# A change to a kernel

A Trainium2 kernel in Tile. Each change is traced through the code before it is run; then its result is given, and at the end why.

## The inputs

From the reference program:

~~~python
kernel_name = 'mk_perceiver_d1_seqx_r2_68bc5c'
~~~

The reference program's inputs, by name, type and shape:

~~~text
x: float32 [8, 64, 512]
ctx_1024: float32 [8, 1601, 512]
L0_xattn_W: float32 [512, 512]
L0_xattn_b: float32 [512]
L0_attn_wq: float32 [512, 1024]
L0_attn_wk: float32 [512, 1024]
L0_attn_wv: float32 [512, 1024]
L0_attn_wo: float32 [1024, 512]
L0_attn_proj: float32 [64, 64]
L0_attn_w1: float32 [512, 2048]
L0_attn_b1: float32 [2048]
L0_attn_w2: float32 [2048, 512]
L0_attn_b2: float32 [512]
L0_attn_g1: float32 [512]
L0_attn_beta1: float32 [512]
L0_attn_g2: float32 [512]
L0_attn_beta2: float32 [512]
L0_ffn_w_router: float32 [512, 8]
L0_ffn_w0: float32 [8, 512, 1024]
L0_ffn_w1: float32 [8, 512, 1024]
L0_ffn_wo: float32 [8, 1024, 512]
~~~

## The kernel

This version passes the check below. Parts that the changes do not touch are left out, as marked.

~~~python
from contextlib import ExitStack
import concourse.bass as bass
import concourse.tile as tile
from concourse import mybir
from concourse.masks import make_identity
from concourse._compat import with_exitstack
F32 = mybir.dt.float32
AF = mybir.ActivationFunctionType
ALU = mybir.AluOpType
AX = mybir.AxisListType
P = 128
B, S, D = 8, 64, 512
LK = 1601
NT = B * S // P
KC = D // P
GK = 512
NG = LK // GK
TAIL = LK - NG * GK - 1
SW = -(-LK // 4)
WIDTHS = [min(SW, LK - SW * g) for g in range(4)]
H, DH = 16, 64
FF = 2048
NE, FE = 8, 1024
NQ = 4
FQ = FE // NQ
R = P // NQ
REST = 3 * R
NI = B * S // P
COLS = 4 * KC + FF // P + KC * NE
HELD = 8
NBIG = 7
LN_EPS = 1e-5
RING = 12
AHEAD = 6
@with_exitstack
def perceiver_kernel(
    ctx: ExitStack,
    tc: tile.TileContext,
    x: bass.AP,
    context: bass.AP,
    context_t: bass.AP,
    context_tail: bass.AP,
    xw: bass.AP,
    xw_t: bass.AP,
    xb: bass.AP,
    wq: bass.AP,
    wk: bass.AP,
    wv: bass.AP,
    wo: bass.AP,
    proj: bass.AP,
    w1: bass.AP,
    w2: bass.AP,
    b2: bass.AP,
    columns: bass.AP,
    e_up: bass.AP,
    e_wo: bass.AP,
    out: bass.AP,
):
    nc = tc.nc
    const = ctx.enter_context(tc.tile_pool(name="const", bufs=1))
    resid = ctx.enter_context(tc.tile_pool(name="resid", bufs=1))
    ring = ctx.enter_context(tc.tile_pool(name="ring", bufs=RING))
    tails = ctx.enter_context(tc.tile_pool(name="tails", bufs=2))
    small = ctx.enter_context(tc.tile_pool(name="small", bufs=2))
    banks = ctx.enter_context(ExitStack())
    ps = banks.enter_context(tc.tile_pool(name="ps", bufs=4, space=bass.MemoryType.PSUM))
    dram = ctx.enter_context(tc.tile_pool(name="dram", bufs=1, space=bass.MemoryType.DRAM))
    mn_dram = dram.tile([B * S, D + NE], F32, name="mn_dram")
    def mm_bank(name):
        return ps.tile([P, 512], F32, tag="mm", name=name)
    def acc_bank(name):
        return ps.tile([P, 512], F32, tag="acc", name=name)
# ... lines 73 to 79 left out
    xs = resid.tile([P, NT, D], F32, name="xs")
    for t in range(0, NT, 2):
        nc.sync.dma_start(xs[:, t : t + 2, :], x[:, t : t + 2, :])
    moe = ctx.enter_context(tc.tile_pool(name="moe", bufs=1))
    mid = ctx.enter_context(ExitStack())
    xinp = mid.enter_context(tc.tile_pool(name="xinp", bufs=1))
    xin = xinp.tile([P, NT, D], F32, name="xin")
    la = mid.enter_context(tc.tile_pool(name="la", bufs=1))
    h_t = la.tile([P, KC, B * S], F32, name="h_t")
    v_sb = la.tile([P, NT, H * DH], F32, name="v_sb")
    xas = ctx.enter_context(ExitStack())
    xa = xas.enter_context(tc.tile_pool(name="xa", bufs=1))
    xa2 = xas.enter_context(tc.tile_pool(name="xa2", bufs=2))
    w_sb = xa.tile([P, KC, D], F32, tag="w", name="w_sb")
    nc.sync.dma_start(w_sb, xw)
    w_t = xa.tile([P, KC, D], F32, name="w_t")
    xb_bc = const.tile([P, D], F32, name="xb_bc")
    col = const.tile([P, COLS], F32, name="col")
    streamed, order, issued = {}, [], [0]
    held, freed = [], set()
    def stream(key, src):
        order.append((key, src))
    def stream_keys(t, g):
        if t < NT:
            for h in range(2):
                src = context_t[2 * t + h, D * SW * g : D * (SW * g + WIDTHS[g])]
                stream(("ctxT", t, g, h), src.rearrange("(p c k) -> p c k", p=P, c=KC))
    def stream_rows(t, g):
        for h in range(2):
            src = context[2 * t + h, g * GK : (g + 1) * GK, :]
            stream(("ctx", t, g, h), src.rearrange("(p c) d -> p c d", c=GK // P))
    stream_keys(0, 0)
    stream("xb", xb.partition_broadcast(P))
    for g in range(1, 4):
        stream_keys(0, g)
    stream("col", columns)
    for g in range(2):
        stream_keys(1, g)
    for t in range(NT):
        stream_rows(t, 0)
        if t == 0:
            stream("xw_t", xw_t)
        stream_keys(t + 1, 2)
        stream_rows(t, 1)
        stream_keys(t + 1, 3)
        stream_rows(t, 2)
        stream(("tail", t), context_tail[t])
        for g in range(2):
            stream_keys(t + 2, g)
        if t == NT - 2:
            for n in range(2):
                stream(("wv", n), wv[n])
    for n in range(2):
        stream(("wq", n), wq[n])
        stream(("wk", n), wk[n])
    for r in range(2):
        stream(("wo", r), wo[r])
    for n in range(FF // 512):
        stream(("w1", n), w1[n])
        stream(("w2", n), w2[n])
    for e in range(NE):
        for q in range(NQ):
            stream(("e_up", e, q), e_up[e, q])
            if q % 2:
                stream(("e_wo", e, q // 2), e_wo[e, q // 2])
    place = {key: i for i, (key, _) in enumerate(order)}
    places_of = {"xb": xb_bc, "col": col, "xw_t": w_t}
    def in_ring(key):
        return key[0] not in places_of and key not in places_of and key[0] != "tail"
    def issue_to(n):
        while issued[0] < min(n, len(order)):
            key, src = order[issued[0]]
            if in_ring(key) and len(held) >= RING:
                if held[0] not in freed:
                    return
                held.pop(0)
            if key in places_of:
                t_ = places_of[key]
                nc.sync.dma_start(t_, src)
            elif key[0] == "tail":
                t_ = tails.tile([P, 2, D], F32, tag="tail", name="_".join(str(k) for k in key))
                nc.sync.dma_start(t_, src)
            else:
                width = WIDTHS[key[2]] if key[0] == "ctxT" else 512
                t_ = ring.tile([P, 4, width], F32, tag="ring", name="_".join(str(k) for k in key))
                nc.sync.dma_start(t_, src)
                held.append(key)
            streamed[key] = t_
            issued[0] += 1
    def done(*keys):
        freed.update(keys)
    def need(*key):
        if key[0] not in ("ctxT", "ctx", "tail", "wv"):
            done(*[k for k in held if place[k] < place[key] - AHEAD + 1])
            issue_to(place[key] + 1 + AHEAD)
        else:
            issue_to(len(order))
        return streamed[key]
    ident = const.tile([P, P], F32, name="ident")
    make_identity(nc, ident)
    eps = const.tile([P, 1], F32, name="eps")
    nc.gpsimd.memset(eps, LN_EPS)
    warm0 = const.tile([P, 1], F32, name="warm0")
    nc.scalar.activation(warm0, eps, AF.Sqrt)
    b2_bc = const.tile([P, D], F32, name="b2_bc")
    g1_c, beta1_c, g2_c, beta2_c = (col[:, i * KC : (i + 1) * KC] for i in range(4))
    b1_c = col[:, 4 * KC : 4 * KC + FF // P]
    router = col[:, 4 * KC + FF // P :].rearrange("p (c e) -> p c e", c=KC)
    proj2 = const.tile([P, DH], F32, name="proj2")
    mask = const.tile([P, S], F32, name="mask")
    nc.gpsimd.memset(mask, 1.0)
    for h in range(2):
        nc.gpsimd.affine_select(
            out=mask[h * S : (h + 1) * S, :],
            in_=mask[h * S : (h + 1) * S, :],
# ... lines 195 to 200 left out
    enum = const.tile([P, NE], F32, name="enum")
    for e in range(NE):
        nc.gpsimd.memset(enum[:, e : e + 1], float(e))
    ones = const.tile([P, P], F32, name="ones")
    nc.gpsimd.memset(ones, 1.0)
    earlier = const.tile([P, P], F32, name="earlier")
    nc.gpsimd.affine_select(
        out=earlier,
        in_=ones,
# ... lines 210 to 215 left out
    slot = const.tile([P, P], F32, name="slot")
    nc.gpsimd.iota(
        slot, pattern=[[1, P]], base=1, channel_multiplier=0, allow_small_or_imprecise_dtypes=True
    )
    slot0 = const.tile([P, P], F32, name="slot0")
    nc.gpsimd.iota(
        slot0, pattern=[[1, P]], base=0, channel_multiplier=0, allow_small_or_imprecise_dtypes=True
    )
    token = const.tile([P, NT], F32, name="token")
    nc.gpsimd.iota(
        token, pattern=[[P, NT]], base=1, channel_multiplier=1, allow_small_or_imprecise_dtypes=True
    )
    spare = const.tile([P, 1], F32, name="spare")
    nc.gpsimd.iota(
        spare, pattern=[[0, 1]], base=B * S, channel_multiplier=1, allow_small_or_imprecise_dtypes=True
    )
    fold = const.tile([P, R], F32, name="fold")
    nc.gpsimd.tensor_tensor(fold, ident[:, 0:R], ident[:, R : 2 * R], ALU.add)
    for q in range(2, NQ):
        nc.gpsimd.tensor_tensor(fold, fold, ident[:, q * R : (q + 1) * R], ALU.add)
    named = const.tile([P, NT, 2], F32, name="named")
    nc.gpsimd.memset(named, 0.0)
    nc.gpsimd.tensor_copy(named[:, :, 0], token)
    number = const.tile([P, NE, NI - 1], F32, name="number")
    nc.gpsimd.iota(
        number,
        pattern=[[NI, NE], [1, NI - 1]],
# ... lines 243 to 246 left out
    which_e = const.tile([P, NE, NI - 1], F32, name="which_e")
    nc.gpsimd.iota(
        which_e,
        pattern=[[1, NE], [0, NI - 1]],
# ... lines 251 to 255 left out
    def evacuate(dst, src):
        turn[0] += 1
        if turn[0] % 2:
            nc.vector.tensor_copy(dst, src)
        else:
            nc.scalar.copy(dst, src)
    def layernorm(dst, src, name):
        mv = small.tile([P, NT, 2], F32, tag="mv", name=f"mv_{name}")
        for t in range(NT):
            st = small.tile([P, 6], F32, tag="st", name=f"st_{name}_{t}")
            nc.vector.bn_stats(st, src[:, t, :])
            nc.vector.bn_aggr(mv[:, t, :], st)
        std = small.tile([P, NT], F32, tag="std", name=f"std_{name}")
        nc.scalar.activation(std, mv[:, :, 1], AF.Sqrt, bias=eps)
        rstd = small.tile([P, NT], F32, tag="rstd", name=f"rstd_{name}")
# ... lines 271 to 275 left out
    def transposed(dst, src, name, scale=None, shift=None):
        for c in range(KC):
            bank = mm_bank(f"tr_{name}_{c}")
            for t in range(NT):
                nc.tensor.transpose(bank[:, t * P : (t + 1) * P], src[:, t, c * P : (c + 1) * P], ident)
            if scale is None:
                evacuate(dst[:, c, :], bank)
            else:
                nc.vector.tensor_scalar(
                    dst[:, c, :], bank, scale[:, c : c + 1], shift[:, c : c + 1], ALU.mult, ALU.add
                )
    def statistics(src, name):
        st = small.tile([P, 6], F32, tag="st", name=f"st_{name}")
        nc.vector.bn_stats(st, src)
        mv = small.tile([P, 2], F32, tag="mv1", name=f"mv_{name}")
        nc.vector.bn_aggr(mv, st)
        std = small.tile([P, 1], F32, tag="std1", name=f"std_{name}")
        nc.scalar.activation(std, mv[:, 1:2], AF.Sqrt, bias=eps)
        return mv, std
    def normalize(dst, src, mv, std, name):
        rstd = small.tile([P, 1], F32, tag="rstd1", name=f"rstd_{name}")
        nc.vector.reciprocal(rstd, std)
        nc.vector.tensor_scalar(dst, src, mv[:, 0:1], rstd, ALU.subtract, ALU.mult)
# ... lines 299 to 303 left out
    def turn_p(t):
        bank = mm_bank(f"tr_p_{t}")
        for c in range(KC):
            nc.tensor.transpose(bank[:, c * P : (c + 1) * P], pn[:, t, c * P : (c + 1) * P], ident)
        nc.scalar.copy(p_t[:, :, t * P : (t + 1) * P], bank.rearrange("p (c q) -> p c q", c=KC))
    pw_t = xa.tile([P, KC, B * S], F32, name="pw_t")
    def pw_half(half, hc):
        cols = slice(half * 2 * P, (half + 1) * 2 * P)
        bank = mm_bank(f"pw_{half}_{hc}")
        for oc in range(KC):
            nc.tensor.matmul(
                bank[:, : 2 * P],
                w_sb[:, oc, hc * P : (hc + 1) * P],
                p_t[:, oc, cols],
                start=(oc == 0),
                stop=(oc == KC - 1),
            )
        nc.scalar.copy(pw_t[:, hc, cols], bank[:, : 2 * P])
# ... lines 322 to 329 left out
    pw_half(0, 3)
    for hc in range(KC):
        pw_half(1, hc)
    pb = xa.tile([P, NT], F32, name="pb")
    for t in range(NT):
        prod = xa2.tile([P, D], F32, tag="tmp", name=f"pb_{t}")
        nc.vector.scalar_tensor_tensor(
            prod, pn[:, t, :], 1.0, xb_bc, ALU.mult, ALU.mult, accum_out=pb[:, t : t + 1]
        )
    nc.gpsimd.memset(v_sb[:, NT - 1, :], 0.0)
    zero = v_sb[:, NT - 1, :]
    table = dram.tile([P, NE * NI, 2], F32, name="table")
    def late_loads():
        nc.sync.dma_start(out[B * S :, :], zero[:, :D])
        nc.sync.dma_start(table.rearrange("p k two -> p (k two)"), zero[:, : NE * NI * 2])
        nc.sync.dma_start(b2_bc, b2.partition_broadcast(P))
        for r in range(2):
            nc.sync.dma_start(proj2[r * DH : (r + 1) * DH, :], proj)
    all_scores, all_rinv, all_et = {}, {}, {}
    def key_group(t, g):
        if t >= NT:
            return
        if g == 0:
            all_scores[t] = xa2.tile([P, LK], F32, tag="scores", name=f"scores_{t}")
        width = WIDTHS[g]
        sc = acc_bank(f"sc_{t}_{g}")
        keys = [need("ctxT", t, g, h) for h in range(2)]
        for c in range(KC):
            for h in range(2):
# ... lines 359 to 366 left out
        nc.scalar.activation(
            all_scores[t][:, g * SW : g * SW + width], sc[:, :width], AF.Identity, bias=pb[:, t : t + 1]
        )
        if g == 3:
            softmax(t)
    def softmax(t):
        scores = all_scores[t]
        negmax = small.tile([P, 1], F32, tag="negmax", name=f"negmax_{t}")
        nc.vector.tensor_reduce(negmax, scores, AX.X, ALU.max, negate=True)
        rowsum = small.tile([P, 1], F32, tag="rowsum", name=f"rowsum_{t}")
        nc.scalar.activation(scores, scores, AF.Exp, bias=negmax, accum_out=rowsum)
        all_rinv[t] = rowsum
    def turn_scores(t):
        scores = all_scores[t]
        rinv = small.tile([P, 1], F32, tag="rinv", name=f"rinv_{t}")
        nc.vector.reciprocal(rinv, all_rinv[t])
        all_rinv[t] = rinv
        e_t = all_et[t] = xa.tile([P, 4 * NG + 1, P], F32, tag="w", name=f"eT_{t}")
        for g in range(NG + 1):
            bank = mm_bank(f"et_{t}_{g}")
            if g < NG:
                for j in range(4):
                    k = g * GK + j * P
                    nc.tensor.transpose(bank[:, j * P : (j + 1) * P], scores[:, k : k + P], ident)
                nc.scalar.copy(e_t[:, 4 * g : 4 * g + 4, :].rearrange("p j q -> p (j q)"), bank)
            else:
                for h in range(2):
                    part = slice(h * S, (h + 1) * S)
                    nc.tensor.matmul(
                        bank[part, :S],
                        scores[part, NG * GK : NG * GK + TAIL],
                        ident[part, part],
                        start=True,
                        stop=True,
                    )
                nc.scalar.copy(e_t[:, 4 * NG, :S], bank[:, :S])
    all_av, all_xo = {}, {}
    def weigh(t, g):
        if g == 0:
            all_av[t] = acc_bank(f"av_{t}")
        av, e_t = all_av[t], all_et[t]
        rows = [need("ctx", t, g, h) for h in range(2)]
        for j in range(4):
            for h in range(2):
                nc.tensor.matmul(
                    av[h * S : (h + 1) * S, :],
                    e_t[:, 4 * g + j, h * S : (h + 1) * S],
                    rows[h][:, j, :],
                    start=(g == 0 and j == 0),
                    stop=False,
                )
        done(*[("ctx", t, g, h) for h in range(2)])
        if g == NG - 1:
            for h in range(2):
                nc.tensor.matmul(
                    av[h * S : (h + 1) * S, :],
                    e_t[h * S : (h + 1) * S, 4 * NG, :S],
                    need("tail", t)[h * S : (h + 1) * S, 0, :],
                    start=False,
                    stop=True,
                )
            av_sb = all_av[t] = xa2.tile([P, D], F32, tag="tmp", name=f"av_sb_{t}")
            nc.vector.scalar_tensor_tensor(
                av_sb, need("tail", t)[:, 1, :], all_scores[t][:, LK - 1 : LK], av, ALU.mult, ALU.add
            )
            nc.vector.tensor_scalar(av_sb, av_sb, all_rinv[t], None, ALU.mult)
    def turn_av(t):
        bank = mm_bank(f"avt_{t}")
        for c in range(KC):
            nc.tensor.transpose(bank[:, c * P : (c + 1) * P], all_av[t][:, c * P : (c + 1) * P], ident)
        av_t = all_av[t] = xa2.tile([P, KC, P], F32, tag="avT", name=f"avT_{t}")
        nc.vector.tensor_copy(av_t.rearrange("p c q -> p (c q)"), bank)
    def attended(t):
        o = all_xo[t] = acc_bank(f"xo_{t}")
        for c in range(KC):
            nc.tensor.matmul(o, all_av[t][:, c, :], w_t[:, c, :], start=(c == 0), stop=(c == KC - 1))
    hns = {}
    def add_and_normalize(t):
        o_sb = xa2.tile([P, D], F32, tag="tmp", name=f"o_sb_{t}")
        nc.vector.tensor_tensor(o_sb, all_xo[t], xb_bc, ALU.add)
        nc.vector.scalar_tensor_tensor(xs[:, t, :], o_sb, 0.0, xs[:, t, :], ALU.max, ALU.add)
        normalize(xin[:, t, :], xs[:, t, :], *statistics(xs[:, t, :], f"xin_{t}"), f"xin_{t}")
        hns[t] = xa2.tile([P, D], F32, tag="tmp", name=f"hn_{t}")
        normalize(hns[t], xin[:, t, :], *statistics(xin[:, t, :], f"h_{t}"), f"h_{t}")
    def turn_h(t):
# ... lines 452 to 454 left out
        for c in range(KC):
            nc.vector.tensor_scalar(
# ... lines 457 to 460 left out
                ALU.mult,
                ALU.add,
            )
    def values(t, n):
        wv_n = need("wv", n)
        bank = mm_bank(f"v_{n}_{t}")
        for c in range(KC):
            nc.tensor.matmul(
                bank, h_t[:, c, t * P : (t + 1) * P], wv_n[:, c, :], start=(c == 0), stop=(c == KC - 1)
            )
        nc.scalar.copy(v_sb[:, t, n * 512 : (n + 1) * 512], bank)
    router_c = const.tile([P, KC, NE], F32, name="router_c")
    def centre_router():
        bank = mm_bank("router_sums")
        for c in range(KC):
            nc.tensor.matmul(bank[:, :NE], ones, router[:, c, :], start=(c == 0), stop=(c == KC - 1))
        nc.vector.scalar_tensor_tensor(
            router_c,
            bank[:, None, :NE].to_broadcast([P, KC, NE]),
            -1.0 / D,
            router,
            ALU.mult,
            ALU.add,
        )
    for g in range(4):
# ... lines 486 to 525 left out
    la1 = las.enter_context(tc.tile_pool(name="la1", bufs=1))
    la2 = las.enter_context(tc.tile_pool(name="la2", bufs=2))
    if True:
        a_t = la1.tile([P, H * DH // P, B * S], F32, name="a_t")
        nj = H * DH // P
        lin, phi, qk_banks, masked, sums = {}, {}, {}, {}, {}
        def linear(j, which):
            w = need(which, j // 4)
            bank = mm_bank(f"{which}_{j}")
            for c in range(KC):
# ... lines 536 to 542 left out
            lin[which, j] = la2.tile([P, B * S], F32, tag=f"lin_{which}", name=f"lin_{which}_{j}")
            nc.scalar.copy(lin[which, j], bank)
        def features(j):
            pr = {which: acc_bank(f"pr_{which}_{j}") for which in ("wq", "wk")}
            for r in range(2):
                rows = slice(r * DH, (r + 1) * DH)
                for which, other in (("wq", r), ("wk", 1 - r)):
                    nc.tensor.matmul(
                        pr[which][other * DH : (other + 1) * DH, :],
                        proj2[rows, :],
                        lin[which, j][rows, :],
                        start=True,
                        stop=True,
                    )
            ex = {}
            for which in pr:
                ex[which] = la2.tile([P, B * S], F32, tag="ex", name=f"ex_{which}_{j}")
                nc.vector.tensor_scalar_min(ex[which], pr[which], 0.0)
                nc.scalar.activation(ex[which], ex[which], AF.Exp)
            for which in pr:
                phi[which, j] = la2.tile([P, B * S], F32, tag=f"phi_{which}", bufs=1, name=f"phi_{which}_{j}")
                nc.vector.scalar_tensor_tensor(phi[which, j], pr[which], 0.0, ex[which], ALU.max, ALU.add)
        def products(j):
            banks_ = [mm_bank(f"qk_{j}_{r}") for r in range(2)]
# ... lines 567 to 578 left out
            for r in range(2):
                m = masked[j, r] = la2.tile([P, NT, S], F32, tag="masked", name=f"masked_{j}_{r}")
# ... lines 581 to 586 left out
        def attend_j(j):
# ... lines 588 to 607 left out
            rden = la2.tile([P, 2, NT * S], F32, tag="rden", bufs=1, name=f"rden_{j}")
# ... lines 609 to 629 left out
        def output(t, js):
            if t not in wo_banks:
                wo_banks[t] = (mm_bank if t < 2 else acc_bank)(f"wo_{t}")
            for j in js:
                nc.tensor.matmul(
                    wo_banks[t],
                    a_t[:, j, t * P : (t + 1) * P],
                    wo_r[j // 4][:, j % 4, :],
                    start=(j == 0),
                    stop=(j == nj - 1),
                )
        features(nj - 1)
        warm2 = small.tile([P, 1], F32, tag="warm2", name="warm2")
# ... lines 643 to 653 left out
        def join(t):
            nc.vector.tensor_tensor(xin[:, t, :], wo_banks[t], xin[:, t, :], ALU.add)
            st = small.tile([P, 6], F32, tag="st", name=f"st_h2_{t}")
            nc.vector.bn_stats(st, xin[:, t, :])
            mv = small.tile([P, 2], F32, tag="mv_h2", name=f"mv_h2_{t}")
            nc.vector.bn_aggr(mv, st)
            std = small.tile([P, 1], F32, tag="std_h2", name=f"std_h2_{t}")
            nc.scalar.activation(std, mv[:, 1:2], AF.Sqrt, bias=eps)
            return mv, std
        def normal(t, mv, std):
            rstd = small.tile([P, 1], F32, tag="rstd1", name=f"rstd_h2_{t}")
            nc.vector.reciprocal(rstd, std)
            nc.vector.tensor_scalar(h2n[:, t, :], xin[:, t, :], mv[:, 0:1], rstd, ALU.subtract, ALU.mult)
# ... lines 667 to 696 left out
    mlp = mid.enter_context(tc.tile_pool(name="mlp", bufs=1))
    mlp2 = mid.enter_context(tc.tile_pool(name="mlp2", bufs=2))
    def hidden(f, tokens):
        w = need("w1", f // 4)
        if f not in hid_banks:
            hid_banks[f] = mm_bank(f"hid_{f}")
        for c in range(KC):
            nc.tensor.matmul(
                hid_banks[f][:, tokens],
                w[:, c, (f % 4) * P : (f % 4 + 1) * P],
                h2_t[:, c, tokens],
                start=(c == 0),
                stop=(c == KC - 1),
            )
# ... lines 711 to 718 left out
    def mlp_out(t, f, hid):
        nc.tensor.matmul(
            acc[t],
            hid[:, t * P : (t + 1) * P],
            need("w2", f // 4)[:, f % 4, :],
            start=(f == 0),
            stop=(f == FF // P - 1),
        )
    hids = []
    nf = FF // P
    for f in range(nf):
        hidden(f, slice(3 * P, 4 * P) if f < 2 else slice(0, 4 * P))
        hid = mlp2.tile([P, B * S], F32, tag="hid", bufs=HELD + 1, name=f"hid_sb_{f}")
# ... lines 732 to 736 left out
    warm = mlp.tile([P, 1], F32, name="warm")
    nc.scalar.activation(warm, eps, AF.Sqrt)
    mn = mlp.tile([P, NT, D + NE], F32, tag="mn", name="mn")
    full = [P, NT, NE]
    rank = moe.tile(full, F32, name="rank")
    spot = moe.tile([P, NT, 2], mybir.dt.uint32, name="spot")
    hot = moe.tile([P, NT, 2, NE], F32, name="hot")
    top = moe.tile([P, NT, NE], F32, name="top")
    chosen = moe.tile([P, NT, 2], F32, name="chosen")
    member = moe.tile(full, F32, name="member")
    members = moe.tile(full, F32, name="members")
    neg_mean = moe.tile([P, 1], F32, name="neg_mean")
    rstds = moe.tile([P, NT], F32, name="rstds")
    HD = D // 2
    def moments(t, st):
        mv = small.tile([P, 2], F32, tag="mv1", name=f"mv_m_{t}")
        nc.vector.bn_aggr(mv, st)
        rstd = rstds[:, t : t + 1]
        nc.scalar.activation(rstd, mv[:, 1:2], AF.Sqrt, bias=eps)
        nc.vector.reciprocal(rstd, rstd)
        return mv, rstd
    def finish(t):
        nc.vector.tensor_tensor(xs[:, t, :], acc[t], xs[:, t, :], ALU.add)
        st = small.tile([P, 6], F32, tag="st", name=f"st_m_{t}")
        nc.vector.bn_stats(st, xs[:, t, :])
        mv, rstd = moments(t, st)
        nc.vector.tensor_scalar(
            mn[:, t, :D], xs[:, t, :], mv[:, 0:1], rstd, ALU.subtract, ALU.mult
        )
        write(t)
    def write(t):
        nc.scalar.dma_start(mn_dram[t * P : (t + 1) * P, :D], mn[:, t, :D])
        nc.gpsimd.dma_start(out[t * P : (t + 1) * P, :], xs[:, t, :])
    def last_chunks(t, part):
        for f in part:
            mlp_out(t, nf - HELD + f, hids[nf - HELD + f])
    m_ts, m_banks, route_banks = {}, {}, {}
    def turn_m(t, chunks=range(KC)):
        bank = m_banks[t, chunks[0]] = mm_bank(f"tr_m_{t}_{chunks[0]}")
        for i, c in enumerate(chunks):
            nc.tensor.transpose(bank[:, i * P : (i + 1) * P], xs[:, t, c * P : (c + 1) * P], ident)
        n = len(chunks)
        m_t = mlp2.tile([P, n, P], F32, tag=f"mT{n}", name=f"m_t_{t}_{chunks[0]}")
        nc.scalar.copy(m_t.rearrange("p c q -> p (c q)"), bank[:, : n * P])
        for i, c in enumerate(chunks):
            m_ts[t, c] = m_t[:, i, :]
    def logits_of(t, chunks=range(KC)):
        if t not in route_banks:
            route_banks[t] = mm_bank(f"router_{t}")
        for c in chunks:
            nc.tensor.matmul(
                route_banks[t][:, :NE], m_ts[t, c], router_c[:, c, :], start=(c == 0), stop=(c == KC - 1)
            )
    wheres = {}
    def choose(t):
        logits = route_banks[t][:, :NE]
        nc.vector.max(out=top[:, t, :], in_=logits)
        where = wheres[t] = small.tile([P, NE], mybir.dt.uint32, tag="where", name=f"where_{t}")
        nc.vector.max_index(out=where, in_max=top[:, t, :], in_values=logits)
        nc.vector.tensor_tensor(
            hot[:, t, :, :],
            enum[:, None, :].to_broadcast([P, 2, NE]),
            where[:, :2, None].to_broadcast([P, 2, NE]),
            ALU.is_equal,
        )
        nc.vector.tensor_tensor(member[:, t, :], hot[:, t, 0, :], hot[:, t, 1, :], ALU.add)
    def count_tile(t):
        nc.vector.tensor_copy(chosen[:, t, :], wheres[t][:, :2])
        if t == 0:
            nc.vector.tensor_copy(members[:, 0, :], member[:, 0, :])
        else:
            nc.vector.tensor_tensor(members[:, t, :], members[:, t - 1, :], member[:, t, :], ALU.add)
    onehots = {}
    rank_banks = {}
    def rank_before(t):
        rank_banks[t] = mm_bank(f"rank_{t}")
        if t > 0:
            nc.tensor.matmul(rank_banks[t][:, :NE], ones, members[:, t - 1, :], start=True, stop=False)
    def rank_tile(t):
        bank = rank_banks[t]
        nc.tensor.matmul(bank[:, :NE], earlier, member[:, t, :], start=(t == 0), stop=True)
        onehots[t] = mlp2.tile([P, P], F32, tag="onehot", bufs=NT, name=f"onehot_{t}")
        nc.vector.tensor_scalar(
            onehots[t], slot0, bank[:, 0:1], member[:, t, 0:1], ALU.is_equal, ALU.mult
        )
        nc.vector.scalar_tensor_tensor(
            rank[:, t, :], bank[:, :NE], 1.0, member[:, t, :], ALU.add, ALU.mult
        )
    rows_done = [0]
    def first_rows(n):
        for i in range(rows_done[0], rows_done[0] + n):
            t, c = divmod(i, KC)
            nc.tensor.matmul(
                first_banks[c // 2][:, (c % 2) * P : (c % 2 + 1) * P],
                mn[:, t, c * P : (c + 1) * P],
                onehots[t],
                start=(t == 0 and c % 2 == 0),
                stop=(t == NT - 1),
                skip_group_check=True,
            )
        rows_done[0] += n
    def tabulate(t):
        r = small.tile([P, 2], F32, tag="r", name=f"r_{t}")
        for k in range(2):
            mine = small.tile([P, NE], F32, tag="which", name=f"mine_{t}_{k}")
# ... lines 842 to 844 left out
        over = small.tile([P, 2], F32, tag="over", name=f"over_{t}")
# ... lines 846 to 848 left out
        at = small.tile([P, 2], F32, tag="at", name=f"at_{t}")
# ... lines 850 to 882 left out
    def half_chunks(h, part):
        for f in part:
            f += nf - HELD
            nc.tensor.matmul(
                second_bank[:, :HD] if h else acc[t][:, :HD],
                hids[f][:, t * P : (t + 1) * P],
                need("w2", f // 4)[:, f % 4, halves[h]],
                start=(h == 1 and f == nf - HELD),
                stop=(f == nf - 1),
            )
    st = small.tile([P, 2, 6], F32, tag="st2", name="st_m_last")
# ... lines 894 to 928 left out
    xg_t0 = [moe.tile([P, 2, P], F32, name=f"xgT_first_{h}") for h in range(2)]
    for h, copy in enumerate([nc.scalar.copy, nc.vector.tensor_copy]):
        copy(xg_t0[h].rearrange("p c q -> p (c q)"), first_banks[h][:, : 2 * P])
    count = moe.tile([P, NE], F32, name="count")
# ... lines 933 to 936 left out
    e2 = moe.tile([P, NT], F32, name="e2")
# ... lines 938 to 940 left out
    r1 = moe.tile([P, NT], F32, name="r1")
# ... lines 942 to 946 left out
    hot2g = moe.tile(full, F32, name="hot2g")
# ... lines 948 to 950 left out
    late = moe.tile([P, NE, NI, 2], F32, name="late")
# ... lines 952 to 956 left out
    pse = ctx.enter_context(tc.tile_pool(name="pse", bufs=1, space=bass.MemoryType.PSUM))
    moe2 = ctx.enter_context(tc.tile_pool(name="moe2", bufs=2))
    if True:
        def side_bank(side, name):
            return pse.tile([P, 512], F32, tag=f"mm{side}", bufs=3 - side, name=name)
        def y_bank(side, name):
            return pse.tile([P, 512], F32, tag=f"y{side}", name=name)
        slots, fetched, turned = {}, {}, {}
        def places(who, n, kind):
            src = moe2.tile([P, n], mybir.dt.uint32, tag=f"src_{kind}", name=f"src_{kind}")
            nc.vector.tensor_scalar(src, who, 1.0, 0.0, ALU.subtract, ALU.max)
            none = moe2.tile([P, n], F32, tag=f"none_{kind}", name=f"none_{kind}")
            nc.vector.tensor_scalar(none, who, 0.0, None, ALU.is_equal)
            dst = moe2.tile([P, n], mybir.dt.uint32, tag=f"dst_{kind}", name=f"dst_{kind}")
            nc.vector.scalar_tensor_tensor(dst, none, spare, src, ALU.mult, ALU.add)
            return src, dst
        def fetch(key, n=P, tag="xg", bufs=4):
            tag = tag if n == P else "xg_part"
            xg = moe2.tile([P, D + NE], F32, tag=tag, bufs=bufs, name=f"xg_{key[0]}_{key[1]}")
# ... lines 976 to 986 left out
        def turn_tile(key, n=P):
# ... lines 988 to 995 left out
            xg_t = moe2.tile(
# ... lines 997 to 1004 left out
        def gated(side, bank, name):
            act = moe2.tile([P, FQ], F32, tag=f"act{side}", name=f"act_{name}")
            nc.scalar.activation(act, bank[:, :FQ], AF.Silu)
            hid = moe2.tile([P, FQ], F32, tag=f"mid{side}", name=f"mid_{name}")
            nc.vector.tensor_tensor(hid, bank[:, FQ:], act, ALU.mult)
            return hid
        def hidden_t(side, hid, name):
            bank = side_bank(side, f"ht_{name}")
            for j in range(2):
                nc.tensor.transpose(bank[:, j * P : (j + 1) * P], hid[:, j * P : (j + 1) * P], ident)
            h_t = moe2.tile([P, 2, P], F32, tag=f"hidT{side}", name=f"hidT_{name}")
            evacuate(h_t.rearrange("p j q -> p (j q)"), bank[:, : 2 * P])
            return h_t
        def add_rows(key, y, n, side):
            _, dst, gate = slots[key]
            y_sb = moe2.tile([P, D], F32, tag=f"ysb{side}", bufs=2 - side, name=f"y_sb_{key[0]}_{key[1]}")
# ... lines 1021 to 1030 left out
        def whole_tile(key, up_of, down_of, between=lambda k: None):
            nm = f"{key[0]}_{key[1]}"
            xg_t = turned[key]
            def up(q):
                bank = side_bank(0, f"up_{nm}_{q}")
                for c in range(KC):
                    nc.tensor.matmul(
                        bank, xg_t[c], up_of[q][:, c, :], start=(c == 0), stop=(c == KC - 1)
                    )
                return gated(0, bank, f"{nm}_{q}")
            def down(q, h_t):
                w = down_of[q // 2]
                for j in range(2):
                    nc.tensor.matmul(
                        y, h_t[:, j, :], w[:, 2 * (q % 2) + j, :], start=(q + j == 0), stop=(q + j == NQ)
                    )
# ... lines 1047 to 1063 left out
        def group(e, up_of, down_of):
# ... lines 1065 to 1069 left out
            for h in range(2):
# ... lines 1071 to 1080 left out
                act = moe2.tile([P, P], F32, tag="act1", name=f"act_{nm}_{h}")
                nc.scalar.activation(act, bank[:, :P], AF.Silu)
                hid.append(moe2.tile([P, P], F32, tag="mid1", name=f"mid_{nm}_{h}"))
                nc.vector.tensor_tensor(hid[h], bank[:, P : 2 * P], act, ALU.mult)
            h_t = {}
            def turn(j):
                bank = side_bank(1, f"ht_{nm}_1") if j else y_bank(1, f"ht_{nm}_0")
                nc.tensor.transpose(bank[:, :P], hid[j], ident)
                h_t[j] = moe2.tile([P, P], F32, tag="hidT1", name=f"hidT_{nm}_{j}")
                (nc.scalar.copy if j else nc.vector.tensor_copy)(h_t[j], bank[:, :P])
            sums = {}
            def down(j, n):
                if j == 0:
                    sums[n] = y_bank(1, f"yq_{nm}_1") if n else side_bank(1, f"yq_{nm}_0")
                for q in range(NQ):
                    nc.tensor.matmul(
                        sums[n][q * R : (q + 1) * R, : D // 2],
                        h_t[j][:, q * R : (q + 1) * R],
                        down_of[q // 2][:, 2 * (q % 2) + j, n * D // 2 : (n + 1) * D // 2],
                        start=(j == 0),
                        stop=(j == 1),
                    )
# ... lines 1103 to 1107 left out
            for n in range(2):
                down(1, n)
                parts.append(moe2.tile([P, D // 2], F32, tag="parts", name=f"parts_{nm}_{n}"))
# ... lines 1111 to 1117 left out
        def three_groups(e, up_of, down_of):
# ... lines 1119 to 1125 left out
            xg_t3 = moe2.tile([P, KC, REST], F32, tag="xgT_three", bufs=1, name=f"xgT3_{nm}")
# ... lines 1127 to 1141 left out
            def turn(g):
                bank = y_bank(1, f"ht_{nm}_{g}")
                for j in range(2):
                    nc.tensor.transpose(bank[:, j * P : (j + 1) * P], hid[g][:, j * P : (j + 1) * P], ident)
                h_t[g] = moe2.tile([P, 2, P], F32, tag="hidT3", name=f"hidT_{nm}_{g}")
                nc.vector.tensor_copy(h_t[g].rearrange("p j q -> p (j q)"), bank[:, : 2 * P])
            def down(g):
# ... lines 1149 to 1158 left out
                parts[g] = moe2.tile([P, D], F32, tag="parts3", name=f"parts_{nm}_{g}")
                nc.scalar.copy(parts[g], bank)
            def folded(g):
                nc.tensor.matmul(y[g * R : (g + 1) * R, :], fold, parts[g], start=True, stop=True)
# ... lines 1163 to 1176 left out
        if True:
            def late_places():
                src, dst = places(late[:, :, :, 0].rearrange("p e i -> p (e i)"), NE * NI, "late")
                for e in range(NE):
                    for i in range(2):
                        k = NI * e + i
                        slots[e, i] = (src[:, k : k + 1], dst[:, k : k + 1])
            few = moe.tile([P, NE], F32, name="few")
            more = moe.tile([P, NE, NI - 1], F32, name="more")
            nc.vector.tensor_scalar(more[:, :, 0], count, float(P + REST), None, ALU.is_gt)
            nc.vector.tensor_scalar(few, count, float(P), 2.0, ALU.is_gt, ALU.mult)
            over = moe.tile([P, NE], F32, name="over_few")
# ... lines 1189 to 1191 left out
            few_i = moe.tile([1, NE], mybir.dt.int32, name="few_i")
            nc.vector.tensor_copy(few_i, few[0:1, :])
            counted = "sums of comparisons of the experts' counts of tokens"
            def load_few():
                _, values = nc.values_load_multi_w_load_instructions(
                    few_i, min_val=0, max_val=2, skip_runtime_bounds_check_because=counted
                )
                return values
            nmore = NE * (NI - 1)
            flat = "p e i -> p (e i)"
            control = moe.tile([1, 2 + 2 * NBIG], mybir.dt.int32, name="control")
            def list_big(k):
                if k == 0:
# ... lines 1205 to 1207 left out
                    while step < nmore:
                        new = moe.tile([P, nmore], F32, name=f"sums_{step}")
# ... lines 1210 to 1216 left out
                    last = moe.tile([1, 1], F32, name="last")
# ... lines 1218 to 1220 left out
                else:
                    by_big = [P, NBIG, nmore]
                    picked = moe.tile(by_big, F32, name="picked")
# ... lines 1224 to 1232 left out
                    numbers = moe.tile([P, 2 * NBIG], F32, name="numbers")
                    for v, values in enumerate([number, which_e]):
                        found = moe.tile(by_big, F32, name=f"found_{v}")
# ... lines 1236 to 1238 left out
                        nc.vector.tensor_reduce(
                            numbers[:, v * NBIG : (v + 1) * NBIG], found, AX.X, ALU.add
                        )
                    nc.vector.tensor_copy(control[:, 1 : 1 + 2 * NBIG], numbers[0:1, :])
# ... lines 1243 to 1267 left out
            def read_big(j):
                pairs = moe2.tile([P, 2], F32, tag=f"pairs_{j > 0}", name=f"pairs_{j}")
                nc.sync.dma_start(pairs, table[:, bass.ds(listed["spots"][j], 1), :].rearrange("p o two -> p (o two)"))
                return pairs
            def fetch_big(j, pairs):
                slots["big", j] = places(pairs[:, 0:1], 1, f"big_{j > 0}")
                fetch(("big", j), P, f"xg_big_{j > 0}", 1)
            def gate_big(j):
                mine = moe2.tile([P, NE], F32, tag=f"mine_{j > 0}", name=f"mine_big_{j}")
                gate = moe2.tile([P, 1], F32, tag=f"gate_{j > 0}", name=f"gate_big_{j}")
# ... lines 1278 to 1288 left out
            def big_tile(j):
                key = ("big", j)
                tiles = {}
                for kind, parts in zip(("up", "wo"), last_weights):
                    tiles.update({(kind, i): part for i, part in enumerate(parts)})
                e = bass.ds(listed["experts"][j], 1)
                for q in range(NQ):
                    nc.sync.dma_start(tiles["up", q], e_up[e, q].rearrange("o p c n -> p (o c) n"))
# ... lines 1297 to 1308 left out
            few_of = []
            every = sorted(ordered | {mybir.EngineType.SP}, key=str)
            def few_tokens(e, up_of, down_of):
                with tc.If(few_of[e] == 1, label=f"three_{e}"):
                    three_groups(e, up_of, down_of)
                with tc.If(few_of[e] == 2):
                    group(e, up_of, down_of)
            def hint_ahead(e):
                with tc.block():
                    tc.mark_branch_hint_location("last_branches" if e == NE - 2 else f"three_{e}", "LikelyTaken", engines=every)
            def all_big(j):
                with tc.If(listed["big"] > j, label=f"big_{j}"):
                    if j + 1 < NBIG:
                        tc.mark_branch_hint_location(f"big_{j + 1}", "LikelyTaken", engines=every)
                    big_tile(j)
                    if j + 1 < NBIG:
                        all_big(j + 1)
            turned[0, 0] = [xg_t0[c // 2][:, c % 2, :] for c in range(KC)]
            for e in range(NE):
                def between(k, e=e):
# ... lines 1329 to 1340 left out
                    if e == 1 and k < 2:
                        list_big(k)
                up_of = [need("e_up", e, q) for q in range(NQ)]
                down_of = [need("e_wo", e, n) for n in range(2)]
                if e == NE - 1:
                    with tc.If(listed["any"] > 0, label="last_branches"):
# ... lines 1347 to 1364 left out
_INS = [
    "x",
    "ctx_1024",
    "ctx_T",
    "ctx_tail",
    "L0_xattn_W",
    "L0_xattn_W_T",
    "L0_xattn_b",
    "L0_attn_wq",
# ... lines 1374 to 1384 left out
_OUTS = [((B * S + P, D), "float32")]
def kernel(**inputs):
    import numpy as _np
    import concourse.bacc as _bacc
    import concourse.tile as _tile
    from concourse import mybir as _mybir
    from concourse.bass_utils import run_bass_kernel_spmd as _run
    nc = _bacc.Bacc("TRN2", target_bir_lowering=False, num_devices=1)
    order = _np.arange(NG * GK).reshape(NG, P, GK // P).transpose(0, 2, 1).reshape(-1)
    order = _np.concatenate([order, _np.arange(NG * GK, LK)])
    by_key = _np.asarray(inputs["ctx_1024"])[:, order, :]
    parts = []
    for g, width in enumerate(WIDTHS):
        part = by_key[:, SW * g : SW * g + width, :].reshape(B, width, KC, P)
        parts.append(part.transpose(0, 3, 2, 1).reshape(B, -1))
    inputs = dict(inputs)
    inputs["ctx_T"] = _np.concatenate(parts, axis=1)
    up = [
        _np.asarray(inputs[f"L0_ffn_w{i}"]).reshape(NE, KC, P, NQ, FQ).transpose(0, 3, 2, 1, 4)
        for i in range(2)
    ]
    inputs["L0_ffn_up"] = _np.concatenate(up, axis=-1)
    cols = [_np.asarray(inputs[f"L0_attn_{n}"]).reshape(-1, P).T for n in ("g1", "beta1", "g2", "beta2", "b1")]
    routed = _np.asarray(inputs["L0_ffn_w_router"]).reshape(KC, P, NE).transpose(1, 0, 2).reshape(P, -1)
    inputs["columns"] = _np.concatenate(cols + [routed], axis=1)
    by_head = _np.asarray(inputs["L0_attn_wk"]).reshape(D, H // 2, 2, DH)
    inputs["L0_attn_wk"] = by_head[:, :, ::-1, :].reshape(D, H * DH)
    inputs["L0_xattn_W_T"] = _np.asarray(inputs["L0_xattn_W"]).T
    tail = _np.asarray(inputs["ctx_1024"])[:, NG * GK :, :]
    last = _np.broadcast_to(tail[:, TAIL:, :], (B, TAIL, D))
    inputs["ctx_tail"] = _np.stack([tail[:, :TAIL, :], last], axis=2).reshape(NT, P, 2, D)
    inputs["x"] = _np.asarray(inputs["x"]).reshape(NT, P, D).transpose(1, 0, 2)
    def by_rows(w):
        w = _np.asarray(w)
        return w.reshape(-1, 4, P, w.shape[-1]).transpose(0, 2, 1, 3)
    def by_cols(w):
        return _np.asarray(w).reshape(KC, P, -1, 512).transpose(2, 1, 0, 3)
    for name in ("L0_xattn_W", "L0_xattn_W_T"):
        inputs[name] = by_rows(inputs[name])[0]
    for name in ("L0_attn_wq", "L0_attn_wk", "L0_attn_wv", "L0_attn_w1"):
        inputs[name] = by_cols(inputs[name])
    for name in ("L0_attn_wo", "L0_attn_w2"):
        inputs[name] = by_rows(inputs[name])
    inputs["L0_ffn_wo"] = by_rows(_np.asarray(inputs["L0_ffn_wo"]).reshape(NE * FE, D)).reshape(NE, 2, P, 4, D)
    arrays, args = {}, []
    for name in _INS:
        a = _np.ascontiguousarray(inputs[name])
        arrays[f"in_{name}_dram"] = a
        args.append(
            nc.dram_tensor(f"in_{name}_dram", a.shape, _mybir.dt.from_np(a.dtype), kind="ExternalInput").ap()
        )
    for i, (shape, dtype) in enumerate(_OUTS):
        dt = _mybir.dt.from_np(_np.dtype(dtype))
        args.append(nc.dram_tensor(f"out_{i}_dram", shape, dt, kind="ExternalOutput").ap())
    with _tile.TileContext(nc) as tc:
        perceiver_kernel(tc, *args)
    r = _run(nc, [arrays], core_ids=[0])
    return r.results[0]["out_0_dram"][: B * S].reshape(B, S, D)
~~~

## The check

Each version is built for the chip and then run in the instruction-level simulator with its race detector on. The run must end, and the outputs must be finite and agree with the reference within bounds. A version can fail by a data race, a semaphore race, a deadlock, NaN or inf, wrong values, a read of memory that it has not written, or a refusal by the build. The simulator fills memory that was never written with NaN and refuses most reads of bytes that still belong to an earlier tile. Tile gives a tile its slot at its first write; tiles of one tag take their slots in the order in which the code first writes them, while other ready work may be reordered; a deadlock over slots is found when the kernel is built.

## Change 1, to the kernel above

~~~diff
--- before.py
+++ after.py
@@ -40,6 +40,7 @@
     context: bass.AP,
     context_t: bass.AP,
     context_tail: bass.AP,
+    context_last: bass.AP,
     xw: bass.AP,
     xw_t: bass.AP,
     xb: bass.AP,
@@ -94,6 +95,11 @@
     nc.sync.dma_start(w_sb, xw)
     w_t = xa.tile([P, KC, D], F32, name="w_t")
     xb_bc = const.tile([P, D], F32, name="xb_bc")
+    half = H * DH // 2
+    xb_in = v_sb[0:1, 0, :D]
+    last_in = [v_sb[:, 2, :half], v_sb[:, 2, half:], v_sb[:, 3, half:], v_sb[:, 1, half:]]
+    for rows in last_in:
+        nc.gpsimd.memset(rows, 0.0)
     col = const.tile([P, COLS], F32, name="col")
     streamed, order, issued = {}, [], [0]
     held, freed = [], set()
@@ -109,9 +115,11 @@
             src = context[2 * t + h, g * GK : (g + 1) * GK, :]
             stream(("ctx", t, g, h), src.rearrange("(p c) d -> p c d", c=GK // P))
     stream_keys(0, 0)
-    stream("xb", xb.partition_broadcast(P))
+    stream("xb", xb.partition_broadcast(1))
     for g in range(1, 4):
         stream_keys(0, g)
+    for t in range(NT):
+        stream(("last", t), context_last[t])
     stream("col", columns)
     for g in range(2):
         stream_keys(1, g)
@@ -143,7 +151,8 @@
             if q % 2:
                 stream(("e_wo", e, q // 2), e_wo[e, q // 2])
     place = {key: i for i, (key, _) in enumerate(order)}
-    places_of = {"xb": xb_bc, "col": col, "xw_t": w_t}
+    places_of = {"xb": xb_in, "col": col, "xw_t": w_t}
+    places_of.update({("last", t): last_in[t][0:P:32, :] for t in range(NT)})
     def in_ring(key):
         return key[0] not in places_of and key not in places_of and key[0] != "tail"
     def issue_to(n):
@@ -157,7 +166,7 @@
                 t_ = places_of[key]
                 nc.sync.dma_start(t_, src)
             elif key[0] == "tail":
-                t_ = tails.tile([P, 2, D], F32, tag="tail", name="_".join(str(k) for k in key))
+                t_ = tails.tile([P, D], F32, tag="tail", name="_".join(str(k) for k in key))
                 nc.sync.dma_start(t_, src)
             else:
                 width = WIDTHS[key[2]] if key[0] == "ctxT" else 512
@@ -330,13 +339,14 @@
     pw_half(0, 3)
     for hc in range(KC):
         pw_half(1, hc)
+    nc.gpsimd.partition_broadcast(xb_bc, xb_in)
     pb = xa.tile([P, NT], F32, name="pb")
     for t in range(NT):
         prod = xa2.tile([P, D], F32, tag="tmp", name=f"pb_{t}")
         nc.vector.scalar_tensor_tensor(
             prod, pn[:, t, :], 1.0, xb_bc, ALU.mult, ALU.mult, accum_out=pb[:, t : t + 1]
         )
-    nc.gpsimd.memset(v_sb[:, NT - 1, :], 0.0)
+    nc.gpsimd.memset(v_sb[:, NT - 1, :D], 0.0)
     zero = v_sb[:, NT - 1, :]
     table = dram.tile([P, NE * NI, 2], F32, name="table")
     def late_loads():
@@ -405,6 +415,9 @@
         if g == 0:
             all_av[t] = acc_bank(f"av_{t}")
         av, e_t = all_av[t], all_et[t]
+        if g == NG - 1:
+            last_bc = xa2.tile([P, D], F32, tag="tmp", name=f"last_bc_{t}")
+            nc.vector.stream_shuffle(last_bc, last_in[t], [0] * 32)
         rows = [need("ctx", t, g, h) for h in range(2)]
         for j in range(4):
             for h in range(2):
@@ -421,13 +434,13 @@
                 nc.tensor.matmul(
                     av[h * S : (h + 1) * S, :],
                     e_t[h * S : (h + 1) * S, 4 * NG, :S],
-                    need("tail", t)[h * S : (h + 1) * S, 0, :],
+                    need("tail", t)[h * S : (h + 1) * S, :],
                     start=False,
                     stop=True,
                 )
             av_sb = all_av[t] = xa2.tile([P, D], F32, tag="tmp", name=f"av_sb_{t}")
             nc.vector.scalar_tensor_tensor(
-                av_sb, need("tail", t)[:, 1, :], all_scores[t][:, LK - 1 : LK], av, ALU.mult, ALU.add
+                av_sb, last_bc, all_scores[t][:, LK - 1 : LK], av, ALU.mult, ALU.add
             )
             nc.vector.tensor_scalar(av_sb, av_sb, all_rinv[t], None, ALU.mult)
     def turn_av(t):
@@ -1367,6 +1380,7 @@
     "ctx_1024",
     "ctx_T",
     "ctx_tail",
+    "ctx_last",
     "L0_xattn_W",
     "L0_xattn_W_T",
     "L0_xattn_b",
@@ -1411,8 +1425,8 @@
     inputs["L0_attn_wk"] = by_head[:, :, ::-1, :].reshape(D, H * DH)
     inputs["L0_xattn_W_T"] = _np.asarray(inputs["L0_xattn_W"]).T
     tail = _np.asarray(inputs["ctx_1024"])[:, NG * GK :, :]
-    last = _np.broadcast_to(tail[:, TAIL:, :], (B, TAIL, D))
-    inputs["ctx_tail"] = _np.stack([tail[:, :TAIL, :], last], axis=2).reshape(NT, P, 2, D)
+    inputs["ctx_tail"] = tail[:, :TAIL, :].reshape(NT, P, D)
+    inputs["ctx_last"] = tail[:, TAIL, :].reshape(NT, 2, D).repeat(2, axis=1)
     inputs["x"] = _np.asarray(inputs["x"]).reshape(NT, P, D).transpose(1, 0, 2)
     def by_rows(w):
         w = _np.asarray(w)
~~~

### Trace

1. The diff in order.
 - Signature: new `context_last` after `context_tail`.
 - Setup: views `xb_in` (partition 0 of `v_sb[:, 0, :512]`) and four `last_in` views of `v_sb`, each memset to zero on gpsimd.
 - Stream list: `xb` becomes one row, and four `("last", t)` entries go before `col`.
 - `places_of`: `xb` goes to `xb_in`, and each `("last", t)` to every 32nd partition of its view.
 - `tails` tile: `[P, 2, D]` becomes `[P, D]`.
 - Before `pb`: gpsimd `partition_broadcast(xb_bc, xb_in)`. The zero memset shrinks to `:D`.
 - `weigh`: a new `last_bc` of tag "tmp", filled by `stream_shuffle`; the tail indexing and the operand of `av_sb` change.
 - `_INS` and host arrays: `ctx_last`, and a smaller `ctx_tail`.

2. Host shapes. NG = 1601 // 512 = 3 and TAIL = 1601 - 1536 - 1 = 64, so `tail` is (8, 65, 512). `tail[:, :64, :].reshape(4, 128, 512)` puts key k of batch 2t+h on partition 64h+k, as plane 0 did before. `tail[:, 64, :].reshape(4, 2, 512).repeat(2, axis=1)` is (4, 4, 512), with rows b, b, b+1, b+1 where b = 2t. `"ctx_last"` follows `"ctx_tail"` in `_INS`, as the parameter does. Argument order agrees.

3. Destination of the last rows. `last_in[t][0:P:32, :]` has partitions 0, 32, 64, 96 and 512 columns; the source is `[4, 512]`. The stride is in dim 0 of a DMA destination. The one-row step limit concerns compute operands; for a DMA the Trainium skill's DMA page takes the partition from dim 0 and warns against whole-partition steps in later dims. Here the later dim is 512 contiguous floats, so the rows land on the four quadrant heads.

4. Does the shuffle give the old broadcast? `stream_shuffle(last_bc, last_in[t], [0] * 32)` copies lane 0 of each 32-partition group over its group. Partitions 0–63 get batch 2t and 64–127 get batch 2t+1. The former plane 1 held exactly that. Its input covers all 128 partitions, of which the DMA wrote four; the other 124 come from `nc.gpsimd.memset(rows, 0.0)`. Nothing unwritten is read. Input and output are both SBUF fp32 starting at partition 0.

5. Do the new keys confuse the ring? For `("last", 0)`, `key[0]` is "last", absent from `places_of`, but `key not in places_of` is false, so `in_ring` returns False and no entry goes to `held`. Places now run: keys (0,0) at 0–1, xb 2, keys (0,1..3) 3–8, last 9–12, col 13, keys (1,0..1) 14–17. Ring entries through 17 number 8 + 4 = 12 = RING, so a call for the whole order passes all `last` entries without freeing anything. `key_group` calls `need("ctxT", ...)`, which calls `issue_to(len(order))`; keys for t precede `weigh(t, 2)`, since scores are needed first. Hence every `last` DMA is traced before its shuffle.

6. Is `xb_in` written before `partition_broadcast` reads it? The first call of `issue_to` is not printed. The old `pb` loop already read `xb_bc`, filled by the same stream entry at the same place 2, and the broadcast stands directly before that loop. An entry traced early enough for the old first reader is traced early enough here. Both sides of the broadcast are SBUF, which gpsimd reaches; `[1, 512]` to `[128, 512]` matches. The Trainium skill does not say more about this instruction. `values(0, 0)` overwrites `xb_in` only after attention of tile 0, long after.

7. The reduced zero area. `zero` is `v_sb[:, 3, :]`; `late_loads` reads `zero[:, :D]`, columns 0–511, and `zero[:, : NE * NI * 2]`, columns 0–63. Both lie inside the memset. `last_in[2]` is `v_sb[:, 3, 512:]`, disjoint. This also shows why the memset had to shrink: a full one, traced after the DMA, would wipe that row.

8. Slots of tag "tmp": two. In `weigh(t, 2)`, `last_bc` takes one and `av_sb` the other; `last_bc` is released after the first vector operation on `av_sb`. Could they wait in a circle? If an earlier tile holds the second slot, it is `hn`, `av_sb` or `o_sb`. `hn` ends with the transposes of `turn_h`, `av_sb` with those of `turn_av`, which need mm banks and not another "tmp" slot. `o_sb` ends inside `add_and_normalize` before `hn` is first written. Tiles are first written in code order, and none of these three holders waits for a later "tmp" tile. For t = 0 the `pb` products have ended. The extra tile costs overlap and no cycle is formed by the printed lines.

9. Space. "tmp" keeps its two 2 KiB slots, `tails` shrinks by 2 KiB per slot, and the views use `v_sb`. No growth.

10. Borrowed bytes against `values`. `values(t, n)` writes `v_sb[:, t, n*512 : (n+1)*512]`. The views are overwritten so: t=0 by `values(2, 0)`, t=1 by `values(2, 1)`, t=2 by `values(3, 1)`, t=3 by `values(1, 1)`. The first two need `h_t` of tile 2, hence `weigh(2, 2)`, which in stream order follows tiles 0 and 1. The third needs tile 3. These are safe through data.

11. The fourth is different. Must `values(1, 1)` be traced after the shuffle in `weigh(3, 2)`? It needs only h of tile 1 and `wv` 1. The stream places `wv` at `t == NT - 2`, after tail 2 and before the ctx rows of tile 3, so both operands can exist before `weigh(3, 2)`. If the call stood earlier, Tile would order the copy after the DMA, and the shuffle would read values instead of the last context row: finite and wrong. The schedule of calls is in the left-out lines 486 to 525, so this cannot be decided. The views avoid both halves of tile 0 and the lower half of tile 1, which fits a schedule with `values(0, *)` and `values(1, 0)` before and `values(1, 1)` after.

12. Ordering of the borrowed writes. Memset, DMA, shuffle and the later scalar copy all touch the same tile `v_sb`, so Tile's access history gives the write-after-write and write-after-read waits. The memsets come before every DMA into the views in code order, and the added SP waits depend on gpsimd work that depends on no stream load.

13. Weighing. Shapes, initialisation, ring counts and slots close on printed lines. The riskiest access is the shuffle of `last_in[3]`, the one borrowed half whose overwriter is not bound by data to come later; no printed line closes or breaks it. If it fails, wrong values come first. A smaller risk is a build rule on `partition_broadcast` or the strided view. The forecast is a pass, with moderate confidence.

Verdict before the run: it passes the check (chance of passing: 66 in 100).

### Result

The version passed the check.

## Why change 1 passed

A near version read memory that it had not written, or went out of bounds:

~~~text
RuntimeError: Attempt to read data for sbuf tensor xb_bc_102 (id: 12) accessed memory that's partially uninitialized
~~~

From that version to this one:

~~~diff
--- before.py
+++ after.py
@@ -96,6 +96,9 @@
     w_t = xa.tile([P, KC, D], F32, name="w_t")
     xb_bc = const.tile([P, D], F32, name="xb_bc")
-    last_in = xa.tile([P, NT, D], F32, name="last_in")
-    nc.gpsimd.memset(last_in, 0.0)
+    half = H * DH // 2
+    xb_in = v_sb[0:1, 0, :D]
+    last_in = [v_sb[:, 2, :half], v_sb[:, 2, half:], v_sb[:, 3, half:], v_sb[:, 1, half:]]
+    for rows in last_in:
+        nc.gpsimd.memset(rows, 0.0)
     col = const.tile([P, COLS], F32, name="col")
     streamed, order, issued = {}, [], [0]
@@ -116,5 +119,6 @@
     for g in range(1, 4):
         stream_keys(0, g)
-    stream("last", context_last)
+    for t in range(NT):
+        stream(("last", t), context_last[t])
     stream("col", columns)
     for g in range(2):
@@ -148,5 +152,6 @@
                 stream(("e_wo", e, q // 2), e_wo[e, q // 2])
     place = {key: i for i, (key, _) in enumerate(order)}
-    places_of = {"xb": xb_bc[0:1, :], "col": col, "xw_t": w_t, "last": last_in[0:P:32, :, :]}
+    places_of = {"xb": xb_in, "col": col, "xw_t": w_t}
+    places_of.update({("last", t): last_in[t][0:P:32, :] for t in range(NT)})
     def in_ring(key):
         return key[0] not in places_of and key not in places_of and key[0] != "tail"
@@ -335,4 +340,5 @@
     for hc in range(KC):
         pw_half(1, hc)
+    nc.gpsimd.partition_broadcast(xb_bc, xb_in)
     pb = xa.tile([P, NT], F32, name="pb")
     for t in range(NT):
@@ -341,5 +347,5 @@
             prod, pn[:, t, :], 1.0, xb_bc, ALU.mult, ALU.mult, accum_out=pb[:, t : t + 1]
         )
-    nc.gpsimd.memset(v_sb[:, NT - 1, :], 0.0)
+    nc.gpsimd.memset(v_sb[:, NT - 1, :D], 0.0)
     zero = v_sb[:, NT - 1, :]
     table = dram.tile([P, NE * NI, 2], F32, name="table")
@@ -412,5 +418,5 @@
         if g == NG - 1:
             last_bc = xa2.tile([P, D], F32, tag="tmp", name=f"last_bc_{t}")
-            nc.vector.stream_shuffle(last_bc, last_in[:, t, :], [0] * 32)
+            nc.vector.stream_shuffle(last_bc, last_in[t], [0] * 32)
         rows = [need("ctx", t, g, h) for h in range(2)]
         for j in range(4):
@@ -1421,5 +1427,5 @@
     tail = _np.asarray(inputs["ctx_1024"])[:, NG * GK :, :]
     inputs["ctx_tail"] = tail[:, :TAIL, :].reshape(NT, P, D)
-    inputs["ctx_last"] = tail[:, TAIL, :].reshape(NT, 2, D).repeat(2, axis=1).transpose(1, 0, 2)
+    inputs["ctx_last"] = tail[:, TAIL, :].reshape(NT, 2, D).repeat(2, axis=1)
     inputs["x"] = _np.asarray(inputs["x"]).reshape(NT, P, D).transpose(1, 0, 2)
     def by_rows(w):
~~~

The easiest place to break was `xb_bc`. The change cuts its load from `xb.partition_broadcast(P)` to one row, while the `pb` loop's `scalar_tensor_tensor` and `add_and_normalize` read all 128 partitions of it. The row now lands in `xb_in`, and `nc.gpsimd.partition_broadcast(xb_bc, xb_in)`, traced directly before the `pb` loop, writes the whole tile first.

The near version shows what that line prevents. There `"xb"` went to `xb_bc[0:1, :]`, and in the differing lines shown the broadcast is added only by the later version. The message names `xb_bc_102` as partially uninitialized: one partition written, 127 not. The reading instruction is not named; likely it is the first `pb` product.

The rule comes from the check and the message: every byte a vector operation's input covers must be written before the read.

The other new partial write is kept safe in a like way. The `last` DMA fills partitions 0, 32, 64 and 96 of each view, and `nc.gpsimd.memset(rows, 0.0)` fills the rest before `stream_shuffle` reads all 128. The memset narrowed to `v_sb[:, NT - 1, :D]` leaves `last_in[2]`, columns 512 to 1023 of that row, untouched. Whether `values(1, 1)` follows the last shuffle stands in left-out lines; the pass shows the values came out right.

The trace in hindsight. Step 6 decided it: the broadcast stands between the one-row load and the first reader. Step 4 covers the same risk for the shuffle. Step 10's "The first two need `h_t` of tile 2, hence `weigh(2, 2)`, which in stream order follows tiles 0 and 1" holds on the printed lines: the first row load of `weigh(2, 2)` is the fifteenth ring entry counted from the first row load of `weigh(1, 2)`, so with `RING = 12` it is issued only after `weigh(1, 2)` has called `done`. Its "The third needs tile 3" also takes `weigh(2, 2)` to be traced before `weigh(3, 2)`, which the ring does not force and the left-out lines decide. Recounted: 12 ring entries through place 17, `last` at 9 to 12, `zero` read to columns 511 and 63; all agree.

Steps 6, 8, 10 (for the third view) and 11 rested on left-out lines: the first `issue_to` call and the order of `values` and `weigh`. The result settles those doubts for this build and simulator run, along with the build's acceptance of `partition_broadcast` and the strided destination; not run on a chip.

To carry over. When a load that filled all partitions is cut to one row or a few, check that a broadcast or a memset writes every remaining partition before the first full-width reader, and that no later memset or borrowed use covers the loaded rows before their last reader.
